# A change to a kernel

A Trainium2 kernel in raw Bass. Each change is traced through the code before it is run; then its result is given, and at the end why.

## The inputs

From the reference program:

~~~python
kernel_name = 'mk_seq_postln_d1_jaxref_r2_eff1e5'
_drawn_inputs = setup_inputs
def setup_inputs(seed: int=0):
    np.random.seed(seed)
    _w = jnp.asarray
    def _L0_attn_setup():
        import jax, jax.numpy as jnp
        import numpy as np
        import math
        NUM_RFS = 512
        DIM = 512
        OUT_DIM = 512
        B, S = (4, 1024)
        def _rfs(xw, ab, AB, gs):
            dot_products = jnp.einsum('...d,rd->...r', xw, ab[:, None] * gs)
            correction = (0.5 * jnp.sum(xw * xw, axis=-1))[..., None] * (ab * ab)
            return 1.0 / math.sqrt(NUM_RFS) * AB * jnp.exp(dot_products - correction)
        key = jax.random.key(seed)
        k1, k2, k3, k4 = jax.random.split(key, 4)
        x = jax.random.normal(k1, (B, S, DIM), dtype=jnp.float32) * 0.03
        input_weights = jax.random.normal(k2, (OUT_DIM, DIM), dtype=jnp.float32) * 0.03
        xis = jax.random.uniform(k3, (NUM_RFS,), dtype=jnp.float32) * 0.5
        proj_matrix = jax.random.normal(k4, (NUM_RFS, DIM), dtype=jnp.float32)
        return {'x': x, 'input_weights': input_weights, 'xis': xis, 'proj_matrix': proj_matrix}
    _L0_attn_in = _L0_attn_setup()
    def _L0_ffn_setup():
        import jax, jax.numpy as jnp
        import numpy as np
        INPUT_SIZE = 512
        OUTPUT_SIZE = 512
        key = jax.random.key(seed)
        kx, kt, kp, ktn, kpn = jax.random.split(key, 5)
        x = jax.random.normal(kx, (8, 1024, INPUT_SIZE), dtype=jnp.float32)
        theta = jax.random.normal(kt, (INPUT_SIZE, OUTPUT_SIZE), dtype=jnp.float32) * 0.02
        phi = jax.random.normal(kp, (INPUT_SIZE, OUTPUT_SIZE), dtype=jnp.float32) * 0.02
        theta_noise = jax.random.normal(ktn, (INPUT_SIZE, OUTPUT_SIZE), dtype=jnp.float32) * 0.01
        phi_noise = jax.random.normal(kpn, (INPUT_SIZE, OUTPUT_SIZE), dtype=jnp.float32) * 0.01
        return {'x': x, 'theta': theta, 'phi': phi, 'theta_noise': theta_noise, 'phi_noise': phi_noise}
    _L0_ffn_in = _L0_ffn_setup()
    _d = {'L0_attn_x': _L0_attn_in['x'], 'L0_attn_input_weights': _L0_attn_in['input_weights'], 'L0_attn_xis': _L0_attn_in['xis'], 'L0_attn_proj_matrix': _L0_attn_in['proj_matrix'], 'L0_ffn_theta': _L0_ffn_in['theta'], 'L0_ffn_phi': _L0_ffn_in['phi'], 'L0_ffn_theta_noise': _L0_ffn_in['theta_noise'], 'L0_ffn_phi_noise': _L0_ffn_in['phi_noise']}
    _x0 = _d['L0_attn_x']
    _d['L0_attn_x'] = jax.random.normal(jax.random.fold_in(jax.random.key(seed), 1), (4, 2048, 512), dtype=_x0.dtype)
    del _x0
    return _d
def setup_inputs(seed=0):
    import zlib
    import numpy as np
    out = dict(_drawn_inputs(seed))
    spreads = {}
    factors = {'L0_ffn_theta': 8.0, 'L0_ffn_theta_noise': 8.0}
    for name, (base, spread) in spreads.items():
        noise = np.random.default_rng([zlib.crc32(name.encode()), seed]).standard_normal(out[name].shape)
        drawn = base * np.exp(spread * noise) if base else spread * noise
        out[name] = jnp.asarray(drawn.astype(out[name].dtype))
    for name, factor in factors.items():
        out[name] = (out[name] * factor).astype(out[name].dtype)
    return out
~~~

## The kernel

This version passes the check below. Parts that the changes do not touch are left out, as marked.

~~~python
from contextlib import ExitStack
import numpy as np
import concourse.bass as bass
from concourse import mybir
P = 128
ALU = mybir.AluOpType
ACT = mybir.ActivationFunctionType
F32 = mybir.dt.float32
F32R = mybir.dt.float32r
EPS = 1e-5
TWO_PI_A = 6.28125
TWO_PI_B = float(np.float32(2 * np.pi - TWO_PI_A))
# ... lines 13 to 15 left out
def build(nc, xT, x, wT, xis, gsT, theta, phi, theta_noise, phi_noise, out):
    T, D = x.shape
    R = gsT.shape[1]
    O = wT.shape[1]
    B = 512
    NB = T // B
    C = D // P
    H = C // 2
    Q = H * P
    assert D == R == O == B == C * P and T % (2 * B) == 0 and NB >= 4
    xT_blocks = xT.rearrange("(c p) (b t) -> b p c t", p=P, t=B)
    x_blocks = x.rearrange("(b c p) d -> b p c d", p=P, c=C)
    out_tiles = out.rearrange("(b c p) d -> b c p d", p=P, c=C)
# ... lines 29 to 31 left out
    with ExitStack() as ctx:
        sb = lambda name, shape, dt=F32: ctx.enter_context(nc.sbuf_tensor(name, shape, dt))
# ... lines 34 to 38 left out
        sem = lambda name: ctx.enter_context(nc.semaphore(name))
# ... lines 40 to 56 left out
        parts = late.rearrange("p (q t i) d -> p q i t d", q=2, i=2)
        turned_squares = [late[:, 4 * p + 2:4 * p + 4] for p in range(2)]
        o_tile = sb("o_tile", [P, 2, D])
# ... lines 60 to 70 left out
        squares = [
            [expo[:, 0, :], expo[:, 1, :], late[:, 4, :], late[:, 5, :]],
            [o_tile[:, 0, :], o_tile[:, 1, :], late[:, 6, :], late[:, 7, :]],
# ... lines 74 to 90 left out
        stats2 = sb("stats2", [P, C, 6])
        mv2 = sb("mv2", [P, C, 2])
        var_eps2 = sb("var_eps2", [P, C])
        rstd2 = sb("rstd2", [P, C])
# ... lines 95 to 102 left out
        turn_ps = [bank(f"turn_ps{k}") for k in range(2)]
        token_ps = [bank(f"token_ps{k}") for k in range(4)]
        xis_loaded = sem("xis_loaded")
        gs_loaded = [sem(f"gs_loaded_{c}") for c in range(C)]
        wT_loaded = [sem(f"wT_loaded_{c}") for c in range(C)]
        theta_loaded = [sem(f"theta_loaded_{c}") for c in range(C)]
        noise_added = [sem(f"noise_added_{k}") for k in range(2 * C)]
        phi_loaded = [sem(f"phi_loaded_{c}") for c in range(C)]
        xT_loaded = sem("xT_loaded")
        x_loaded = [sem("x_loaded_even"), sem("x_loaded_odd")]
        norms_stored, norms_loaded = sem("norms_stored"), sem("norms_loaded")
        out_stored = [sem("out_stored_0"), sem("out_stored_1")]
        ones_made, squares_made = sem("ones_made"), sem("squares_made")
        squares_summed, block_squares_summed = sem("squares_summed"), sem("block_squares_summed")
        norm_done, norm_copied = sem("norm_done"), sem("norm_copied")
        ident_made, exponent_set, half_ab_made = sem("ident_made"), sem("exponent_set"), sem("half_ab_made")
        gs_hi_made, gs_lo_made = sem("gs_hi_made"), sem("gs_lo_made")
        wT_hi_made, wT_lo_made = sem("wT_hi_made"), sem("wT_lo_made")
        AB_made, W_scale_made = sem("AB_made"), sem("W_scale_made")
        W_hi_made, W_made = sem("W_hi_made"), sem("W_made")
        trig_step, turns_made = sem("trig_step"), sem("turns_made")
        angle_step, angle_made = sem("angle_step"), sem("angle_made")
        sine_made = sem("sine_made")
# ... lines 126 to 133 left out
        quarter_done, first_copied, joined = sem("quarter_done"), sem("first_copied"), sem("joined")
# ... lines 135 to 137 left out
        sumsq_done = sem("sumsq_done")
        columns_cleared, norms_turned = sem("columns_cleared"), sem("norms_turned")
        xT_hi_made, xT_lo_made = sem("xT_hi_made"), sem("xT_lo_made")
        project_done, expo_made, exp_done, F_made = sem("project_done"), sem("expo_made"), sem("exp_done"), sem("F_made")
        mix_done, y_made, stats_made, mv_made = sem("mix_done"), sem("y_made"), sem("stats_made"), sem("mv_made")
        var_made, rstd_made, z_made = sem("var_made"), sem("rstd_made"), sem("z_made")
        turn_done, zT_hi_made, zT_made = sem("turn_done"), sem("zT_hi_made"), sem("zT_made")
# ... lines 145 to 151 stand in the diff
        STORE_CREDIT = 16
        PHASE_ORDER = [(j, part) for j in range(C) for part in range(2)]
        PHASE_ORDER_FIRST = [(j, part) for part in range(2) for j in range(C)]
        PLAIN = 2
        QUARTER_ORDER = ["M1", "M6", "M7", "M5", "M2", "M4", "M3"]
# ... lines 157 to 163 stand in the diff
        HALF_SUMS = ["S1", "S2", "S3", "S4"]
        QUARTER_SUMS = ["T1", "T4", "T3", "T2"]
        SUMS_ORDER = ["T1", "T3", "T2", "T4"]
        def joins_done(b, p, order, *names):
            return 2 * JOINS * (b - PLAIN) + JOINS * p + JOIN_CREDIT + max(order.index(name) for name in names) + 1
        NORMS_ON_PE = 2
        norm_ps = [turn_ps[1], token_ps[0]]
# ... lines 171 to 173 left out
        QUARTER_PS = [
            {"M1": m1, "M6": token_ps[1], "M7": token_ps[2], "M5": token_ps[3], "M2": project_ps[0], "M4": project_ps[1], "M3": turn_ps[0]}
            for m1 in (token_ps[0], turn_ps[1])
        ]
        QUARTER_PS_LAST = {"M1": token_ps[0], "M6": token_ps[1], "M7": token_ps[2], "M5": token_ps[3],
                           "M2": token_ps[0], "M4": project_ps[0], "M3": project_ps[1]}
        block = ctx.enter_context(nc.Block())
        @block.sync
        def _(sp):
            def store_norms(q, k):
                sp.wait_ge(norms_turned, q - NORMS_ON_PE + 1)
                by_square = norms_dram[k].rearrange("(c s r) -> s c r", c=C, r=32)
                for s in range(P // 32):
                    sp.dma_start(by_square[s], norm_row[32 * s:32 * s + C, k, :]).then_inc(norms_stored, 16)
            def fetch_norms(q, k):
                sp.wait_ge(norms_stored, 64 * (q - NORMS_ON_PE + 1))
                sp.dma_start(norm_bc[:, k, :], norms_dram[k].partition_broadcast(P)).then_inc(norms_loaded, 16)
            def load_theta(c):
                sp.wait_ge(gs_lo_made, c + 1)
                sp.dma_start(theta_angle[:, c, :], by_chunk(theta)[:, c, :]).then_inc(theta_loaded[c], 16)
            def load_phi(c):
                sp.dma_start(phi_angle[:, c, :], by_chunk(phi)[:, c, :]).then_inc(phi_loaded[c], 16)
            def store_out(b, j):
                sp.wait_ge(out_made, C * b + j + 1)
                sp.dma_start(out_tiles[b][j], o_tile[:, j % 2, :]).then_inc(out_stored[j % 2], 16)
            def store_squares(b, p):
                sp.wait_ge(squares_turned, 2 * (b - PLAIN) + p + 1)
                rows = turned_dram[p].rearrange("(k r) (a t) -> a r k t", r=32, t=32)
                for a in range(P // 32):
                    src = turned_squares[p][32 * a:32 * a + 32].rearrange("r i (k t) -> r (i k) t", t=32)
                    sp.dma_start(rows[a], src).then_inc(squares_stored[p], 16)
            def fetch_halves(b, p):
                sp.wait_ge(squares_stored[p], 64 * (b - PLAIN + 1))
                first, second = turned_dram[p].rearrange("(i c q) n -> i q c n", i=2, q=P)
                place = lambda lo, hi: zT_raw[:, p, lo * Q:hi * Q].rearrange("q (c n) -> q c n", n=P)
                sp.dma_start(place(0, 2), first).then_inc(halves_landed[p], 16)
                sp.dma_start(place(6, 7), second[:, 0:H]).then_inc(halves_landed[p], 16)
                sp.dma_start(place(2, 3), second[:, H:C]).then_inc(halves_landed[p], 16)
            sp.sem_inc(out_stored[0], STORE_CREDIT)
            sp.sem_inc(out_stored[1], STORE_CREDIT)
            for c in range(C):
                sp.dma_start(gs_raw[:, c, :], by_chunk(gsT)[:, c, :]).then_inc(gs_loaded[c], 16)
                sp.dma_start(z[:, c, :], by_chunk(wT)[:, c, :]).then_inc(wT_loaded[c], 16)
            sp.dma_start(ab[:, :], xis.rearrange("(c p) -> p c", p=P),
                         allow_slow_non_contiguous=True).then_inc(xis_loaded, 16)
            sp.dma_start(xT_first, xT_blocks[0]).then_inc(xT_loaded, 16)
            for c in range(C):
                load_theta(c)
            sp.dma_start(x_tok[:, 1], x_blocks[1]).then_inc(x_loaded[1], 16)
            sp.wait_ge(xT_hi_made, 1)
            sp.dma_start(xT_second, xT_blocks[1]).then_inc(xT_loaded, 16)
            sp.dma_start(x_tok[:, 0], x_blocks[0]).then_inc(x_loaded[0], 16)
# ... lines 226 to 229 left out
            def step(b, slot, ahead, first=False, moved=False):
                if moved:
                    store_squares(b, 0)
                if not first:
                    store_out(b - 1, 0)
                    store_out(b - 1, 1)
# ... lines 236 to 239 left out
                if ahead:
                    sp.wait_ge(y_made, C * (b + 1))
                    sp.dma_start(x_tok[:, slot], x_blocks[b + 2]).then_inc(x_loaded[slot], 16)
                    sp.wait_ge(project_done, C * (b + 3))
                    sp.dma_start(xT_raw[:, :, :], xT_blocks[b + 2]).then_inc(xT_loaded, 16)
                if not first:
                    store_out(b - 1, 2)
                    store_out(b - 1, 3)
# ... lines 248 to 251 left out
            sp.wait_ge(y_made, C * 2)
            sp.dma_start(x_tok[:, 1], x_blocks[3]).then_inc(x_loaded[1], 16)
            sp.wait_ge(project_done, C * 4)
            sp.dma_start(xT_raw[:, :, :], xT_blocks[3]).then_inc(xT_loaded, 16)
            for j in range(C):
                store_out(0, j)
            store_norms(4, 0)
            fetch_norms(4, 0)
            with sp.Fori(1, NB // 2 - 1) as pair:
                for slot in range(2):
# ... lines 262 to 269 stand in the diff
            for k in range(2):
                sp.wait_ge(out_stored[k], STORE_CREDIT + 16 * NB * C // 2)
        @block.gpsimd
        def _(pool):
            pool.memset(norm_col[:, :, :], 0.0).then_inc(columns_cleared, 1)
            pool.memset(neg_half[:, :], -0.5).then_inc(exponent_set, 1)
            pool.memset(eps[:, :], EPS).then_inc(exponent_set, 1)
            pool.memset(minus_one[:, :], -1.0).then_inc(exponent_set, 1)
            pool.memset(ones[:, :], 1.0).then_inc(ones_made, 1)
            pool.memset(ident[:, :], 0.0).then_inc(ident_made, 1)
            pool.wait_ge(ident_made, 1)
            pool.affine_select(out=ident[:, :], in_=ident[:, :], compare_op=ALU.not_equal, fill=1.0,
                               base=0, pattern=[[-1, P]], channel_multiplier=1).then_inc(ident_made, 1)
# ... lines 283 to 285 left out
            def add_noise(buf, c, noise, loaded, n):
                pool.wait_ge(loaded[c], 16)
                pool.dma_start(buf[:, c, :], by_chunk(noise)[:, c, :], accum_op=ALU.add).then_inc(noise_added[n + c], 16)
            steps = 0
            def count_turns(angles, whole_turns, c, n, offset):
# ... lines 291 to 293 left out
                if offset:
                    pool.tensor_scalar(angle, angle, offset, 1.0, ALU.add, ALU.mult).then_inc(trig_step, 1)
                    steps += 1
                    pool.wait_ge(trig_step, steps)
                pool.tensor_scalar(turns, angle, 1.0 / (2 * np.pi), ROUNDER, ALU.mult, ALU.add).then_inc(trig_step, 1)
                steps += 1
                pool.wait_ge(trig_step, steps)
                pool.tensor_scalar(turns, turns, -ROUNDER, -TWO_PI_A, ALU.add, ALU.mult).then_inc(trig_step, 1)
                steps += 1
                pool.wait_ge(trig_step, steps)
                pool.tensor_tensor(angle, angle, turns, ALU.add).then_inc(turns_made, 1)
# ... lines 305 to 310 left out
            def inverse_root(b, j, mv_ready, moments, shift, shifted, shifted_made, root, root_made):
                n = C * b + j + 1
                pool.wait_ge(mv_ready, n)
                pool.tensor_tensor(shifted[:, j:j + 1], moments[:, j, 1:2], shift, ALU.add).then_inc(shifted_made, 1)
# ... lines 315 to 318 left out
            def root2(b, j, shift):
                inverse_root(b, j, mv2_made, mv2, shift, var_eps2, var2_made, rstd2, rstd2_made)
            def make_damp(b):
                pool.wait_ge(mv_made, C * (b + 1))
                pool.tensor_tensor(damp[:, :], mv[:, :, 1], eps[:, :], ALU.add).then_inc(damp_made, 1)
                pool.wait_ge(damp_made, 2 * b - 1)
                pool.tensor_tensor(damp[:, :], damp[:, :], eps[:, :], ALU.mult).then_inc(damp_made, 1)
            def sum_chunks(k, raw):
                pool.wait_ge(sine_made, 4 * C)
                pool.tensor_tensor(chunk_sums[k], raw[:, 0:H, :], raw[:, H:C, :], ALU.add).then_inc(chunk_sums_made, 1)
                pool.wait_ge(chunk_sums_made, 2 * k + 1)
                pool.tensor_tensor(chunk_sums[k][:, 0, :], chunk_sums[k][:, 0, :], chunk_sums[k][:, 1, :],
                                   ALU.add).then_inc(chunk_sums_made, 1)
# ... lines 332 to 336 left out
            def pair_sum(b, p):
                pool.wait_ge(square_done, 2 * C * b + C * p + C + SQUARE_CREDIT)
                pool.tensor_tensor(parts[:, p, :, 0, :], parts[:, p, :, 0, :], parts[:, p, :, 1, :], ALU.add).then_inc(sum_made, 2)
            def pair_residual2(b, p):
                pool.wait_ge(mag_made, C * b + 2 * p + 2)
                pool.tensor_tensor(parts[:, p, :, 0, :], z[:, 2 * p:2 * p + 2, :], parts[:, p, :, 0, :], ALU.add).then_inc(y2_made, 2)
            def pair_scale2(b, p):
                n = C * b + 2 * p + 2
                both = slice(2 * p, 2 * p + 2)
                pool.wait_ge(mv2_made, n)
                pool.wait_ge(damp_made, 2 * b)
                pool.tensor_tensor(var_eps2[:, both], mv2[:, both, 1], damp[:, both], ALU.add).then_inc(var2_made, 2)
                pool.tensor_tensor(neg_mean2[:, both], mv2[:, both, 0], minus_one[:, :], ALU.mult).then_inc(neg_mean2_made, 2)
                pool.wait_ge(var2_made, n)
                pool.tensor_tensor(rstd2[:, both], var_eps2[:, both], neg_half[:, :], ALU.pow).then_inc(rstd2_made, 2)
                pool.wait_ge(rstd2_made, n)
                pool.wait_ge(neg_mean2_made, n - C)
                pool.tensor_tensor(shift2[:, both], neg_mean2[:, both], rstd2[:, both], ALU.mult).then_inc(shift2_made, 2)
# ... lines 355 to 367 left out
                root2(0, j, eps[:, 0:1])
            make_damp(1)
            pair_sum(1, 0)
            pair_residual2(1, 0)
            def step(b):
                pair_sum(b - 1, 1)
                pair_scale2(b - 1, 0)
                pair_scale2(b - 1, 1)
# ... lines 376 to 387 stand in the diff
        @block.scalar
        def _(act):
            act.sem_inc(square_done, SQUARE_CREDIT)
            def sum_square(q, j, slot, k):
                n = C * (q - NORMS_ON_PE) + j
                if not (isinstance(q, int) and n == 0):
                    act.wait_ge(sumsq_done, n)
                nc.scalar.activation(unused[:, :], x_tok[:, slot, j, :], ACT.Square,
                                     accum_out=norm_col[:, k, j:j + 1]).then_inc(sumsq_done, 1)
            def square_columns(q, c, src):
                nc.scalar.activation(squares[q][c], src[:, c, :], ACT.Square).then_inc(squares_made, 1)
# ... lines 399 to 429 left out
            for n, (q, j) in enumerate(FIRST_EXPONENTS):
# ... lines 431 to 451 left out
            def first_step():
# ... lines 453 to 455 left out
                def square(j, part):
                    act.wait_ge(phase_done, PHASE_ORDER_FIRST.index((j, part)) + 1)
                    nc.scalar.activation((re2_first, im2_first)[part][:, j, :], first_phase_ps[part][j][:, :],
                                         ACT.Square).then_inc(square_done, 1)
                def magnitude(j):
                    act.wait_ge(sum_made, j + 1)
                    nc.scalar.activation(mag_first[:, j, :], re2_first[:, j, :], ACT.Sqrt).then_inc(mag_made, 1)
# ... lines 463 to 497 left out
            def pair_roots(b, p):
                act.wait_ge(sum_made, C * b + 2 * p + 2)
                nc.scalar.activation(parts[:, p, :, 0, :], parts[:, p, :, 0, :], ACT.Sqrt).then_inc(mag_made, 2)
            def norm2(b, j):
                p, i = j // 2, j % 2
                act.wait_ge(shift2_made, C * (b - 1) + j + 1)
                act.wait_ge(out_stored[i], 32 * b + 16 * p + STORE_CREDIT)
                nc.scalar.activation(o_tile[:, i, :], parts[:, p, i, 0, :], ACT.Identity, scale=rstd2[:, j:j + 1],
                                     bias=shift2[:, j:j + 1]).then_inc(out_made, 1)
            def second_step():
# ... lines 508 to 530 left out
                def square(j, part):
                    use = 2 * j + part
                    if j >= 2:
                        act.wait_ge(out_made, 2 * part + (j - 2) + 1)
                    act.wait_ge(phase_done, 2 * C * b + use + 1)
                    nc.scalar.activation(parts[:, j // 2, j % 2, part, :], token_ps[use % 4][:, :],
                                         ACT.Square).then_inc(square_done, 1)
# ... lines 538 to 560 left out
                pair_roots(b, 0)
                square(3, 0)
                square(3, 1)
            def step(b, pair, slot, more, ahead):
                s = b - PLAIN
                order = QUARTER_ORDER if more else QUARTER_ORDER_LAST
                join_order = JOIN_ORDER if more else JOIN_ORDER_LAST
# ... lines 568 to 570 left out
                def round_first(p):
                    act.wait_ge(turn_done, C * PLAIN + 2 * p + 1)
                    nc.scalar.activation(zT_hi[:, p, 0:2 * Q], turn_ps[0][:, :], ACT.Copy).then_inc(halves_hi_made, 1)
                def round_second(p):
                    act.wait_ge(turn_done, C * PLAIN + 2 * p + 2)
# ... lines 576 to 581 left out
                def copy_first(p):
                    act.wait_ge(quarter_done, 2 * QUARTERS * s + QUARTERS * p + order.index("M1") + 1)
                    from_bank = (QUARTER_PS[p] if more else QUARTER_PS_LAST)["M1"]
                    nc.scalar.activation(parts[:, p, 0, 0, :], from_bank[:, :], ACT.Copy).then_inc(first_copied, 1)
                def square_tile(p, i):
                    act.wait_ge(joined, joins_done(b, p, join_order, *(("C11", "C12"), ("C21", "C22"))[i]))
                    nc.scalar.activation(parts[:, p, i, :, :], parts[:, p, i, :, :], ACT.Square).then_inc(square_done, 2)
                def load_table(function):
                    nc.scalar.activation(table_sink[:, :], ab[:, 0:1], function)
                pair_roots(b - 1, 1)
                norm2(b - 1, 0)
                norm2(b - 1, 1)
                if more:
                    load_table(ACT.Exp)
                    norm2(b - 1, 2)
                    norm2(b - 1, 3)
# ... lines 598 to 606 left out
                    load_table(ACT.Sqrt)
# ... lines 608 to 610 left out
                            sum_square(b + 3, j, slot, 1 - slot)
                        act.wait_ge(xT_loaded, 16 * (b + 3))
                        round_columns(0)
                        round_columns(1)
                    copy_first(1)
                    square_tile(0, 1)
                    square_tile(0, 0)
                    pair_roots(b, 0)
# ... lines 619 to 624 stand in the diff
                round_half_sums(0)
                norm2(b - 1, 2)
                norm2(b - 1, 3)
                round_first(1)
                round_second(1)
                round_half_sums(1)
# ... lines 631 to 644 stand in the diff
                for slot in range(2):
# ... lines 646 to 656 stand in the diff
            def project_part(o, c, j, rhs_hi, rhs_lo):
                cols = slice(j * P, (j + 1) * P)
                nc.tensor.matmul(o, gs_hi[:, c, cols], rhs_hi[:, c, :], start=(c == 0), stop=False)
                nc.tensor.matmul(o, gs_hi[:, c, cols], rhs_lo[:, c, :], start=False, stop=False)
                return nc.tensor.matmul(o, gs_lo[:, c, cols], rhs_hi[:, c, :], start=False, stop=(c == C - 1))
            def project(j, bank):
                for c in range(C):
# ... lines 664 to 683 left out
            def sum_norms(q):
                nc.tensor.matmul(norm_ps[q][:, :], ones[:, :], squares[q][0], start=True, stop=True).then_inc(norm_done, 1)
# ... lines 686 to 720 left out
            def turn(b, j):
                pe.wait_ge(y_made, C * b + j + 1)
                if j >= 2:
                    pe.wait_ge(half_sums_made, 8 * (b - PLAIN) + 4)
# ... lines 725 to 731 left out
            def first_step():
# ... lines 733 to 741 left out
                for j in range(C):
                    pe.wait_ge(square_done, SQUARE_CREDIT - C + j + 1)
# ... lines 744 to 750 left out
                for part, js in ((0, range(C)), (1, range(2)), (1, (2,)), (1, (3,))):
                    made = (cos_made, sin_made)[part]
                    for c in range(C):
                        pe.wait_ge(made, c + 1)
# ... lines 755 to 762 left out
            def second_step():
                b = 1
                pe.wait_ge(F_made, C * (b + 1))
                for j in range(C):
                    pe.wait_ge(square_done, 2 * C * b + SQUARE_CREDIT - C + j + 1)
# ... lines 768 to 779 left out
                for j, part in PHASE_ORDER:
# ... lines 781 to 785 left out
                    else:
                        pe.wait_ge(square_done, 2 * C * b + SQUARE_CREDIT + use - 3)
# ... lines 788 to 805 left out
            def pair_products(b, p):
                s = b - PLAIN
                o = lambda name: QUARTER_PS[p][name][:, :]
                for name in QUARTER_ORDER:
# ... lines 810 to 816 left out
                    if name == "M6":
# ... lines 818 to 820 left out
                        else:
                            pe.wait_ge(joined, joins_done(b, 0, JOIN_ORDER, "U"))
                        quarter_product(o(name), half_sum(p, "S2"), quarter_sum("T2"))
                    if name == "M7":
                        if p == 0:
                            pe.wait_ge(y_made, C * b + 3)
                        else:
                            pe.wait_ge(joined, joins_done(b, 0, JOIN_ORDER, "V"))
                        quarter_product(o(name), half_sum(p, "S3"), quarter_sum("T3"))
                    if name == "M5":
                        if p == 0:
                            pe.wait_ge(y_made, C * b + 4)
                        else:
                            pe.wait_ge(joined, joins_done(b, 0, JOIN_ORDER, "W", "C22"))
                        quarter_product(o(name), half_sum(p, "S1"), quarter_sum("T1"))
                    if name == "M2":
                        if p == 0:
                            pe.wait_ge(expo_made, C * (b + 2) + 1)
                        else:
                            pe.wait_ge(joined, joins_done(b, 0, JOIN_ORDER, "C11"))
                        quarter_product(o(name), half(p, 1), quarter(cos_hi, cos_lo, H))
                    if name == "M4":
                        if p == 0:
                            pe.wait_ge(expo_made, C * (b + 2) + 2)
                        else:
                            pe.wait_ge(joined, joins_done(b, 0, JOIN_ORDER, "C21"))
                        quarter_product(o(name), half(p, 2), quarter_sum("T4"))
                    if name == "M3":
                        if p == 0:
                            pe.wait_ge(expo_made, C * (b + 2) + 3)
                        else:
                            pe.wait_ge(joined, joins_done(b, 0, JOIN_ORDER, "C12"))
                        quarter_product(o(name), half_sum(p, "S4"), quarter(low_sin_hi, low_sin_lo, 0))
            def last_pair_products(b, p):
                s = b - PLAIN
                o = lambda name: QUARTER_PS_LAST[name][:, :]
                for name in QUARTER_ORDER_LAST:
                    if name == "M1":
# ... lines 859 to 861 left out
                        else:
                            pe.wait_ge(joined, joins_done(b, 0, JOIN_ORDER_LAST, "C11"))
                        quarter_product(o(name), half(p, 0), quarter(cos_hi, cos_lo, 0))
                    if name == "M6":
# ... lines 866 to 868 left out
                        else:
                            pe.wait_ge(joined, joins_done(b, 0, JOIN_ORDER_LAST, "U"))
                        quarter_product(o(name), half_sum(p, "S2"), quarter_sum("T2"))
                    if name == "M7":
                        if p == 0:
                            pe.wait_ge(y_made, C * b + 3)
                        else:
                            pe.wait_ge(joined, joins_done(b, 0, JOIN_ORDER_LAST, "V"))
                        quarter_product(o(name), half_sum(p, "S3"), quarter_sum("T3"))
                    if name == "M5":
                        if p == 0:
                            pe.wait_ge(y_made, C * b + 4)
                        else:
                            pe.wait_ge(joined, joins_done(b, 0, JOIN_ORDER_LAST, "W", "C22"))
# ... lines 883 to 889 left out
                    if name == "M4":
                        pe.wait_ge(halves_lo_made, 2 * MOVED + 2 * p + 2)
                        if p == 1:
                            pe.wait_ge(joined, joins_done(b, 0, JOIN_ORDER_LAST, "C21"))
                        quarter_product(o(name), half(p, 2), quarter_sum("T4"))
                    if name == "M3":
                        if p == 1:
                            pe.wait_ge(joined, joins_done(b, 0, JOIN_ORDER_LAST, "C12"))
                        quarter_product(o(name), half_sum(p, "S4"), quarter(low_sin_hi, low_sin_lo, 0))
            BEFORE_MIX = [("U",), ("U",), ("V",), ("W", "C22")]
            BEFORE_PROJECT = [("C11",), ("C21",), ("C12",), ("C12",)]
            def step(b, behind_plain=False):
                pe.wait_ge(F_made, C * (b + 1))
                for j in range(C):
                    if behind_plain:
                        pe.wait_ge(square_done, 2 * C * b + SQUARE_CREDIT - C + j + 1)
                    else:
                        pe.wait_ge(joined, joins_done(b - 1, 1, JOIN_ORDER, *BEFORE_MIX[j]))
                    mix(b, j)
                pe.wait_ge(xT_lo_made, C * (b + 2))
                for j in range(C):
                    if not behind_plain:
                        pe.wait_ge(joined, joins_done(b - 1, 1, JOIN_ORDER, *BEFORE_PROJECT[j]))
# ... lines 913 to 917 left out
            def last_step(b):
                pe.wait_ge(F_made, C * (b + 1))
                for j in range(C - 1):
                    pe.wait_ge(joined, joins_done(b - 1, 1, JOIN_ORDER, *BEFORE_MIX[j]))
                    mix(b, j)
                pe.wait_ge(joined, joins_done(b - 1, 1, JOIN_ORDER, "C12"))
# ... lines 924 to 930 left out
            step(PLAIN, behind_plain=True)
            with pe.Fori(PLAIN + 1, NB - 1) as b:
                step(b)
            last_step(NB - 1)
        @block.vector
        def _(dve):
            dve.sem_inc(zT_made, TURN_CREDIT)
            tt, ts, stt = nc.vector.tensor_tensor, nc.vector.tensor_scalar, nc.vector.scalar_tensor_tensor
            def lower(dst, whole, hi):
                return tt(dst, whole, hi.bitcast(F32), ALU.subtract)
            def exponent(n, j, k, bank, to):
                dve.wait_ge(project_done, n + 1)
                stt(out=expo[:, to, :], in0=norm_bc[:, k, :], scalar=neg_half_ab[:, j:j + 1],
                    in1=bank[:, :], op0=ALU.mult, op1=ALU.add).then_inc(expo_made, 1)
# ... lines 945 to 953 left out
            a = squares[0]
            dve.wait_ge(squares_made, 2)
            tt(a[0], a[0], a[1], ALU.add).then_inc(squares_summed, 1)
            dve.wait_ge(squares_made, C)
            tt(a[2], a[2], a[3], ALU.add).then_inc(squares_summed, 1)
            dve.wait_ge(squares_summed, 2)
            tt(a[0], a[0], a[2], ALU.add).then_inc(squares_summed, 1)
# ... lines 961 to 973 left out
            a = squares[1]
            dve.wait_ge(squares_made, C + 2)
            tt(a[0], a[0], a[1], ALU.add).then_inc(block_squares_summed, 1)
            dve.wait_ge(squares_made, 2 * C)
            tt(a[2], a[2], a[3], ALU.add).then_inc(block_squares_summed, 1)
            first_banks = [token_ps, project_ps + turn_ps]
            for n, (q, j) in enumerate(FIRST_EXPONENTS):
                dve.wait_ge(norm_copied, q + 1)
                exponent(C * q + j, j, q, first_banks[q][j], n % 2)
                if n == 1:
                    dve.wait_ge(block_squares_summed, 2)
                    tt(a[0], a[0], a[2], ALU.add).then_inc(block_squares_summed, 1)
# ... lines 986 to 993 left out
            def reduce_angle(angles, whole_turns, c, n):
                nonlocal steps
                dve.wait_ge(turns_made, n + c + 1)
                stt(out=angles[:, c, :], in0=whole_turns[:, c, :], scalar=TWO_PI_B / TWO_PI_A, in1=angles[:, c, :],
                    op0=ALU.mult, op1=ALU.add).then_inc(angle_step, 1)
# ... lines 999 to 1013 left out
            def halves(n, j, src, src_made, st, st_made):
                dve.wait_ge(src_made, n)
                nc.vector.bn_stats(st[:, j, :], src).then_inc(st_made, 1)
            def moments(j, st, m, m_made):
                nc.vector.bn_aggr(m[:, j, :], st[:, j, :]).then_inc(m_made, 1)
            def normalise(n, j, dst, src, root_made, m, root, dst_made):
                dve.wait_ge(root_made, n)
                ts(dst, src, m[:, j, 0:1], root[:, j:j + 1], ALU.subtract, ALU.mult).then_inc(dst_made, 1)
            def first_residual2(j):
                dve.wait_ge(mag_made, j + 1)
                tt(mag_first[:, j, :], z[:, j, :], mag_first[:, j, :], ALU.add).then_inc(y2_made, 1)
            def first_stats2(j):
                halves(j + 1, j, mag_first[:, j, :], y2_made, stats2, stats2_made)
            def first_moments2(j):
                dve.wait_ge(stats2_made, j + 1)
                moments(j, stats2, mv2, mv2_made)
            def first_norm2(j):
                dve.wait_ge(out_stored[j % 2], 16 * (j // 2) + STORE_CREDIT)
                normalise(j + 1, j, o_tile[:, j % 2, :], mag_first[:, j, :], rstd2_made, mv2, rstd2, out_made)
            def residual1(b, slot, j):
                dve.wait_ge(mix_done, C * b + j + 1)
                tt(z[:, j, :], token_ps[j][:, :], x_tok[:, slot, j, :], ALU.add).then_inc(y_made, 1)
# ... lines 1036 to 1039 left out
            def moments1(j):
                moments(j, stats, mv, mv_made)
            def plain_norm1(b, j):
                normalise(C * b + j + 1, j, z[:, j, :], z[:, j, :], rstd_made, mv, rstd, z_made)
# ... lines 1044 to 1050 left out
            def pair_stats2(b, p, i):
                dve.wait_ge(y2_made, C * b + 2 * p + 2)
                nc.vector.bn_stats(stats2[:, 2 * p + i, :], parts[:, p, i, 0, :]).then_inc(stats2_made, 1)
            def pair_stats2_made(b, p):
                dve.wait_ge(stats2_made, C * b + 2 * p + 2)
            def pair_moments2(p):
                for i in range(2):
                    moments(2 * p + i, stats2, mv2, mv2_made)
# ... lines 1059 to 1066 left out
            def first_step():
# ... lines 1068 to 1119 left out
                def add_squares(j):
                    dve.wait_ge(square_done, C + j + 1 + SQUARE_CREDIT)
                    tt(re2_first[:, j, :], re2_first[:, j, :], im2_first[:, j, :], ALU.add).then_inc(sum_made, 1)
# ... lines 1123 to 1128 left out
            def second_step():
                b, slot = 1, 1
                dve.wait_ge(x_loaded[slot], 16)
                dve.wait_ge(y2_made, 1)
# ... lines 1133 to 1137 left out
                dve.wait_ge(y2_made, 2)
# ... lines 1139 to 1141 left out
                dve.wait_ge(y2_made, 3)
# ... lines 1143 to 1147 left out
                dve.wait_ge(y2_made, 4)
# ... lines 1149 to 1181 left out
                tt(T1, upper_sin, upper_cos, ALU.subtract).then_inc(sums_made, 1)
                dve.wait_ge(sums_made, 1)
                tt(T3, lower_sin, upper_sin, ALU.subtract).then_inc(sums_made, 1)
# ... lines 1185 to 1187 left out
                tt(T2, lower_sin, T1, ALU.subtract).then_inc(sums_made, 1)
                dve.wait_ge(sums_made, 3)
                tt(T4, lower_cos, T2, ALU.subtract).then_inc(sums_made, 1)
# ... lines 1191 to 1208 left out
                pair_stats2(b, 0, 0)
            def pair_residual2(b, p):
                dve.wait_ge(mag_made, C * b + 2 * p + 2)
                tt(parts[:, p, :, 0, :], z[:, 2 * p:2 * p + 2, :], parts[:, p, :, 0, :], ALU.add).then_inc(y2_made, 2)
            def step(b, pair, slot, more, ahead):
                s = b - PLAIN
                order = QUARTER_ORDER if more else QUARTER_ORDER_LAST
                join_order = JOIN_ORDER if more else JOIN_ORDER_LAST
# ... lines 1217 to 1220 left out
                def sum_halves(p, A11, A12, A21, A22):
                    n = 8 * s + 4 * p
                    S1, S2, S3, S4 = [zT_raw[:, p, (3 + k) * Q:(4 + k) * Q] for k in range(4)]
                    tt(S1, A22, A21, ALU.add).then_inc(half_sums_made, 1)
                    tt(S3, A11, A21, ALU.subtract).then_inc(half_sums_made, 1)
                    dve.wait_ge(half_sums_made, n + 1)
                    tt(S2, S1, A11, ALU.subtract).then_inc(half_sums_made, 1)
                    dve.wait_ge(half_sums_made, n + 3)
                    tt(S4, A12, S2, ALU.subtract).then_inc(half_sums_made, 1)
# ... lines 1230 to 1249 left out
                def joins(p, name):
                    dve.wait_ge(joined, joins_done(b, p, join_order, name))
                def product(p, name):
                    return (QUARTER_PS[p] if more else QUARTER_PS_LAST)[name][:, :]
                def join_u(p):
                    dve.wait_ge(first_copied, 2 * s + p + 1)
                    after(p, "M6")
                    tt(parts[:, p, 0, 1, :], product(p, "M6"), parts[:, p, 0, 0, :], ALU.add).then_inc(joined, 1)
                def join_v(p):
                    dve.wait_ge(out_made, C * (b - 1) + 2 * p + 2)
                    after(p, "M7")
                    joins(p, "U")
                    tt(parts[:, p, 1, 0, :], product(p, "M7"), parts[:, p, 0, 1, :], ALU.add).then_inc(joined, 1)
                def join_w(p):
                    after(p, "M5")
                    tt(parts[:, p, 0, 1, :], product(p, "M5"), parts[:, p, 0, 1, :], ALU.add).then_inc(joined, 1)
                def join_c11(p):
                    after(p, "M2")
                    tt(parts[:, p, 0, 0, :], product(p, "M2"), parts[:, p, 0, 0, :], ALU.add).then_inc(joined, 1)
                def join_c12(p):
                    after(p, "M3")
                    joins(p, "W")
# ... lines 1272 to 1282 stand in the diff
                residual1(b, slot, 0)
                pair_moments2(0)
                stats1(b, 0)
                stats1_made(b, 0)
                residual1(b, slot, 1)
                moments1(0)
                if more:
                    turn_squares(0)
                    pair_residual2(b - 1, 1)
                    pair_stats2(b - 1, 1, 0)
                    residual1(b, slot, 2)
                    pair_stats2(b - 1, 1, 1)
                    pair_stats2_made(b - 1, 1)
                    stats1(b, 1)
                    pair_moments2(1)
# ... lines 1298 to 1325 left out
                    join_c21(0)
# ... lines 1327 to 1336 left out
                    join_c21(1)
                    join_c12(1)
                    pair_stats2(b, 0, 0)
# ... lines 1340 to 1344 left out
                pair_stats2(b - 1, 1, 0)
                pair_stats2(b - 1, 1, 1)
                pair_stats2_made(b - 1, 1)
                residual1(b, slot, 2)
                pair_moments2(1)
# ... lines 1350 to 1355 left out
                stats1(b, 3)
                stats1_made(b, 3)
                moments1(3)
                half_sums(0)
                split_half_sums(0)
                split_first(1)
                split_second(1)
                join_u(0)
# ... lines 1364 to 1381 stand in the diff
                for slot in range(2):
# ... lines 1383 to 1405 stand in the diff
    x = np.asarray(inputs["L0_attn_x"])
    tokens = x.reshape(-1, x.shape[-1])
    w = np.asarray(inputs["L0_attn_input_weights"])
    gs = np.asarray(inputs["L0_attn_proj_matrix"])
    laid = {
        "xT": tokens.T, "x": tokens, "wT": w.T, "xis": inputs["L0_attn_xis"], "gsT": gs.T,
        "theta": inputs["L0_ffn_theta"], "phi": inputs["L0_ffn_phi"],
# ... lines 1413 to 1424 left out
~~~

## The check

Each version is built for the chip and then run in the instruction-level simulator with its race detector on. The run must end, and the outputs must be finite and agree with the reference within bounds. A version can fail by a data race, a semaphore race, a deadlock, NaN or inf, wrong values, a read of memory that it has not written, or a refusal by the build. The simulator fills memory that was never written with NaN and refuses most reads of bytes that still belong to an earlier tile.

## Change 1, to the kernel above

~~~diff
--- before.py
+++ after.py
@@ -145,7 +145,7 @@
         phase_done, square_done, sum_made, mag_made = sem("phase_done"), sem("square_done"), sem("sum_made"), sem("mag_made")
         y2_made, stats2_made, mv2_made = sem("y2_made"), sem("stats2_made"), sem("mv2_made")
         var2_made, rstd2_made, out_made = sem("var2_made"), sem("rstd2_made"), sem("out_made")
-        last_residual_made, last_out_made = sem("last_residual_made"), sem("last_out_made")
+        last_sum_made, last_residual_made, last_out_made = sem("last_sum_made"), sem("last_residual_made"), sem("last_out_made")
         WARM_UP = 8
         TURN_CREDIT = 2
         SQUARE_CREDIT = 2 * C
@@ -157,7 +157,7 @@
         QUARTER_ORDER_LAST = ["M1", "M4", "M2", "M6", "M7", "M5", "M3"]
         QUARTERS = len(QUARTER_ORDER)
         JOIN_ORDER = ["U", "V", "C22", "W", "C11", "C21", "C12"]
-        JOIN_ORDER_LAST = ["U", "C11", "V", "C22", "C21", "W", "C12"]
+        JOIN_ORDER_LAST = ["U", "C11", "V", "C21", "C22", "W", "C12"]
         JOINS = len(JOIN_ORDER)
         JOIN_CREDIT = 3
         MOVED = NB - 1 - PLAIN
@@ -262,8 +262,6 @@
                     step(pair * 2 + slot, slot, True, moved=True)
             for slot in range(2):
                 step(NB - 2 + slot, slot, False, moved=(slot == 0))
-            store_out(NB - 1, 0)
-            store_out(NB - 1, 1)
             for i in range(2):
                 sp.wait_ge(last_out_made, i + 1)
                 sp.dma_start(out_tiles[NB - 1][2 + i], z[:, i, :]).then_inc(out_stored[i], 16)
@@ -376,12 +374,19 @@
                 make_damp(b)
                 pair_sum(b, 0)
                 pair_residual2(b, 0)
-            with pool.Fori(PLAIN, NB) as b:
+            with pool.Fori(PLAIN, NB - 1) as b:
                 step(b)
-            pool.wait_ge(square_done, 2 * C * NB + SQUARE_CREDIT - 1)
-            pool.tensor_tensor(parts[:, 1, 1, 0, :], parts[:, 1, 1, 0, :], parts[:, 1, 1, 1, :], ALU.add).then_inc(sum_made, 1)
-            pool.wait_ge(mag_made, C * NB - 1)
-            pool.tensor_tensor(parts[:, 1, 1, 0, :], z[:, 3, :], parts[:, 1, 1, 0, :], ALU.add).then_inc(last_residual_made, 1)
+            def last_sum(n, squares, p, i):
+                pool.wait_ge(square_done, 2 * C * (NB - 1) + SQUARE_CREDIT + squares)
+                pool.tensor_tensor(parts[:, p, i, 0, :], parts[:, p, i, 0, :], parts[:, p, i, 1, :], ALU.add).then_inc(last_sum_made, 1)
+            pair_sum(NB - 2, 1)
+            pair_scale2(NB - 2, 0)
+            pair_scale2(NB - 2, 1)
+            make_damp(NB - 1)
+            last_sum(1, 2, 0, 1)
+            pool.wait_ge(mag_made, C * (NB - 1) + 2)
+            pool.tensor_tensor(parts[:, 0, 0, 0, :], z[:, 0, :], parts[:, 0, 0, 0, :], ALU.add).then_inc(last_residual_made, 1)
+            last_sum(2, 7, 1, 1)
             pair_scale2(NB - 1, 0)
             root2(NB - 1, 2, damp[:, 2:3])
             root2(NB - 1, 3, damp[:, 3:4])
@@ -619,6 +624,9 @@
                     square_tile(1, 1)
                     square_tile(1, 0)
                     return
+                def root_tile(p, i, made, n):
+                    act.wait_ge(made, n)
+                    nc.scalar.activation(parts[:, p, i, 0, :], parts[:, p, i, 0, :], ACT.Sqrt).then_inc(mag_made, 1)
                 round_first(0)
                 round_second(0)
                 copy_first(0)
@@ -631,14 +639,17 @@
                 square_tile(0, 1)
                 copy_first(1)
                 square_tile(0, 0)
-                pair_roots(b, 0)
+                root_tile(0, 1, last_sum_made, 1)
+                root_tile(0, 0, sum_made, C * b + 1)
                 def square_part(name, i, part):
                     act.wait_ge(joined, joins_done(b, 1, join_order, name))
                     nc.scalar.activation(parts[:, 1, i, part, :], parts[:, 1, i, part, :], ACT.Square).then_inc(square_done, 1)
                 square_part("C11", 0, 0)
-                square_part("C22", 1, 1)
-                square_part("C21", 1, 0)
+                square_part("C21", 1, 1)
+                square_part("C22", 1, 0)
                 square_part("C12", 0, 1)
+                root_tile(1, 1, last_sum_made, 2)
+                root_tile(1, 0, sum_made, C * b + 2)
             first_step()
             second_step()
             with act.Fori(1, NB // 2 - 1) as pair:
@@ -646,11 +657,10 @@
                     step(pair * 2 + slot, pair, slot, True, True)
             step(NB - 2, NB // 2 - 1, 0, True, False)
             step(NB - 1, NB // 2 - 1, 1, False, False)
-            for n, i in enumerate((1, 0)):
-                act.wait_ge(sum_made, C * NB - 1 + n)
-                nc.scalar.activation(parts[:, 1, i, 0, :], parts[:, 1, i, 0, :], ACT.Sqrt).then_inc(mag_made, 1)
-            norm2(NB - 1, 0)
-            norm2(NB - 1, 1)
+            for j in range(2):
+                norm2(NB - 1, j)
+                act.wait_ge(out_made, C * (NB - 1) + j + 1)
+                act.dma_start(out_tiles[NB - 1][j], o_tile[:, j, :]).then_inc(out_stored[j], 16)
         @block.tensor
         def _(pe):
             pe.sem_inc(joined, JOIN_CREDIT)
@@ -1272,11 +1282,21 @@
                     tt(parts[:, p, 0, 1, :], product(p, "M3"), parts[:, p, 0, 1, :], ALU.add).then_inc(joined, 1)
                 def join_c21(p):
                     after(p, "M4")
-                    tt(parts[:, p, 1, 0, :], product(p, "M4"), parts[:, p, 1, 0, :], ALU.add).then_inc(joined, 1)
+                    joins(p, "V")
+                    tt(parts[:, p, 1, 0 if more else 1, :], product(p, "M4"), parts[:, p, 1, 0, :], ALU.add).then_inc(joined, 1)
                 def join_c22(p):
                     after(p, "M5")
-                    joins(p, "V")
-                    tt(parts[:, p, 1, 1, :], product(p, "M5"), parts[:, p, 1, 0, :], ALU.add).then_inc(joined, 1)
+                    joins(p, "V" if more else "C21")
+                    tt(parts[:, p, 1, 1 if more else 0, :], product(p, "M5"), parts[:, p, 1, 0, :], ALU.add).then_inc(joined, 1)
+                def sum_tile(p, squares):
+                    dve.wait_ge(square_done, 2 * C * b + SQUARE_CREDIT + squares)
+                    tt(parts[:, p, 0, 0, :], parts[:, p, 0, 0, :], parts[:, p, 0, 1, :], ALU.add).then_inc(sum_made, 1)
+                def residual_tile(p, i, n):
+                    dve.wait_ge(mag_made, n)
+                    tt(parts[:, p, i, 0, :], z[:, 2 * p + i, :], parts[:, p, i, 0, :], ALU.add).then_inc(y2_made, 1)
+                def stats_tile(j, made, n):
+                    dve.wait_ge(made, n)
+                    nc.vector.bn_stats(stats2[:, j, :], parts[:, j // 2, j % 2, 0, :]).then_inc(stats2_made, 1)
                 dve.wait_ge(x_loaded[slot], 16 * (pair + 1))
                 pair_stats2(b - 1, 0, 1)
                 pair_stats2_made(b - 1, 0)
@@ -1364,18 +1384,34 @@
                 join_c11(0)
                 half_sums(1)
                 join_v(0)
+                join_c21(0)
                 join_c22(0)
-                join_c21(0)
                 join_w(0)
                 join_c12(0)
                 split_half_sums(1)
+                sum_tile(0, 4)
+                residual_tile(0, 1, C * b + 1)
+                stats_tile(1, y2_made, C * b + 1)
                 join_u(1)
                 join_c11(1)
                 join_v(1)
+                join_c21(1)
                 join_c22(1)
-                join_c21(1)
                 join_w(1)
                 join_c12(1)
+                stats_tile(0, last_residual_made, 1)
+                sum_tile(1, 8)
+                dve.wait_ge(stats2_made, C * b + 2)
+                moments(0, stats2, mv2, mv2_made)
+                moments(1, stats2, mv2, mv2_made)
+                residual_tile(1, 1, C * b + 3)
+                residual_tile(1, 0, C * b + 4)
+                for i in range(2):
+                    stats_tile(2 + i, y2_made, C * b + 3)
+                    dve.wait_ge(stats2_made, C * b + 3 + i)
+                    moments(2 + i, stats2, mv2, mv2_made)
+                for i in range(2):
+                    normalise(C * b + 3 + i, 2 + i, z[:, i, :], parts[:, 1, i, 0, :], rstd2_made, mv2, rstd2, last_out_made)
             first_step()
             second_step()
             with dve.Fori(1, NB // 2 - 1) as pair:
@@ -1383,23 +1419,6 @@
                     step(pair * 2 + slot, pair, slot, True, True)
             step(NB - 2, NB // 2 - 1, 0, True, False)
             step(NB - 1, NB // 2 - 1, 1, False, False)
-            b, n = NB - 1, C * NB - 2
-            pair_stats2(b, 0, 0)
-            dve.wait_ge(sum_made, C * NB - 1)
-            dve.wait_ge(square_done, 2 * C * NB + SQUARE_CREDIT)
-            tt(parts[:, 1, 0, 0, :], parts[:, 1, 0, 0, :], parts[:, 1, 0, 1, :], ALU.add).then_inc(sum_made, 1)
-            pair_stats2(b, 0, 1)
-            pair_stats2_made(b, 0)
-            pair_moments2(0)
-            dve.wait_ge(mag_made, C * NB)
-            tt(parts[:, 1, 0, 0, :], z[:, 2, :], parts[:, 1, 0, 0, :], ALU.add).then_inc(y2_made, 1)
-            for i in range(2):
-                dve.wait_ge(*((y2_made, n + 1), (last_residual_made, 1))[i])
-                nc.vector.bn_stats(stats2[:, 2 + i, :], parts[:, 1, i, 0, :]).then_inc(stats2_made, 1)
-                dve.wait_ge(stats2_made, n + i + 1)
-                moments(2 + i, stats2, mv2, mv2_made)
-            for i in range(2):
-                normalise(n + i + 1, 2 + i, z[:, i, :], parts[:, 1, i, 0, :], rstd2_made, mv2, rstd2, last_out_made)
 def kernel(**inputs):
     import concourse.bacc as _bacc
     from concourse.bass_utils import run_bass_kernel_spmd as _run
~~~

### Trace

1. The diff, in order.
 - Adds semaphore `last_sum_made`.
 - `JOIN_ORDER_LAST` becomes U, C11, V, C21, C22, W, C12.
 - SP loses `store_out(NB - 1, 0)` and `store_out(NB - 1, 1)` before the two `z` stores, which count on `out_stored[i]`.
 - Pool: the loop ends at `NB - 1`, and the last trip is unrolled with `last_sum` and a one-tile residual.
 - ACT: `root_tile` replaces pair roots in the last step, the square parts of C21/C22 swap, and ACT issues two output DMAs on `out_stored[j]`.
 - DVE: C21/C22 swap places in `parts[:, p, 1, :]` in the last step, and tile-wise sums, residuals and statistics move into it.

2. Joins. Is each index consistent with issue? DVE issues U, C11, V, C21, C22, W, C12 for both p, matching the new list. In the last step C21 writes slot 1 from V in slot 0, after `joins(p, "V")`. C22 then overwrites slot 0 after `joins(p, "C21")`, so V is read by C21 before it is lost. With `more`, C21 still works in place on slot 0, and its added V wait is index 1 of JOIN_ORDER, before C21. Slot 1's old content is also safe, because `join_v` waits for `out_made` of the previous block's tiles.

3. PSUM reuse. M4 uses `project_ps[0]`; for p = 1 PE waits for `joins_done(b, 0, JOIN_ORDER_LAST, "C21")`, now index 3, which is the join that reads M4. M5 waits for the larger of W and C22, which is W at index 5. M1, M6, M7 and M3 wait for C11, U, V and C12. Every wait is by name, so it follows the reorder. M2's lines are left out and not in the diff.

4. Square counts, with C = 4, b = NB - 1 and base 8b + 8. ACT squares tile (0,1) to +2, tile (0,0) to +4, then C11, C21, C22, C12 to +5, +6, +7, +8. `last_sum(1, 2, 0, 1)` needs +2: tile (0,1) is first. `sum_tile(0, 4)` needs +4: tile (0,0) is second. `last_sum(2, 7, 1, 1)` needs C21 in (1,1) and C22 in (1,0), both done at +7. `sum_tile(1, 8)` needs C12. ACT is a strict FIFO, so the four counts name the right squares.

5. Roots and residuals.
 - `sum_made` stands at 4b after Pool's `pair_sum(NB - 2, 1)`, and DVE raises it to 4b+1 and 4b+2, which `root_tile(0, 0)` and `root_tile(1, 0)` wait for. Pool's increment precedes, through `pair_roots(b - 1, 1)` on ACT.
 - `mag_made` goes 4b+1 for (0,1), 4b+2 for (0,0), 4b+3 for (1,1), 4b+4 for (1,0). The consumers ask for exactly these.
 - `y2_made`: 4b+1 after (0,1), then 4b+2 and 4b+3; the tile (0,0) uses `last_residual_made`. The waits 4b+1 and 4b+3 agree.

6. Statistics and scale. `stats2_made` reaches 4b+2 before moments 0 and 1, then 4b+3 and 4b+4. `mv2_made` 4b+2 lets `pair_scale2(NB - 1, 0)` run; 4b+3 and 4b+4 serve the two `root2` calls. `rstd2_made` 4b+3 and 4b+4 release the two normalisations. Is `mv2` overwritten while Pool still reads the previous block? DVE first waits for `last_residual_made`, after Pool passed `var2_made` and `neg_mean2_made` waits of `pair_scale2(NB - 2, ...)`. That closes it.

7. Deadlock. DVE's `residual_tile(0, 1, ...)` waits for ACT, which first runs `copy_first(1)` and `square_tile(0, 0)`. These need M1 of p = 1, whose bank wait is C11 of p = 0, and `split_first(1)`; DVE issued both earlier. Pool's `make_damp(NB - 1)` needs `moments1(3)`, also earlier. ACT's square parts come after `root_tile(0, 0)`, which needs `sum_tile(0, 4)`, before DVE's p = 1 joins. No cycle.

8. Buffers at the tail. `normalise` writes `z[:, 0, :]`, last read by Pool's residual, and DVE waited on `last_residual_made`. `z[:, 1, :]` was read by DVE itself, with `y2_made` awaited by `stats_tile(1)`. ACT's DMA waits for `out_made` at 4b + j + 1 before reading `o_tile`. The final total is 16 + 32·NB per `out_stored`: two stores per parity per block. It agrees.

9. What did the removed SP stores order? Each held SP at `sp.wait_ge(out_made, C * b + j + 1)`. So formerly a `z` store was issued only after `norm2(NB - 1, 0)` and `norm2(NB - 1, 1)` had passed their waits. Those waits are `act.wait_ge(out_stored[i], 32 * b + 16 * p + STORE_CREDIT)`, with b = NB - 1 and p = 0: 32(NB - 1) + 16. Reaching it is meant to say that credit 16 and all stores through block NB - 2 have landed, store (NB - 2, 2) for i = 0 and (NB - 2, 3) for i = 1 being the last.

10. Can another increment meet that wait now? The `z` store adds 16 to the same `out_stored[i]` and waits only for `last_out_made`. That comes from DVE's normalise, behind Pool's `root2(NB - 1, 2, ...)`, behind DVE moments, behind `mag_made` from `root_tile(1, 0)`. ACT's `norm2(NB - 1, 0)` follows `root_tile(1, 0)`, and nothing in that chain waits for it. So the `z` increment and the ACT wait are unordered. Numbers with NB = 16 (8192 tokens): the wait is 496; before store (14, 2) completes the count is 480; either that store or the `z` store brings it to 496.

11. Does SP's issue order close this? Store (NB - 2, 2) is issued before the `z` store, but the Trainium skill's page on DMA states that completion is not FIFO per issuing engine, and that two DMAs in flight on one semaphore can let a wait pass before the earlier one has landed. No printed line waits for store (NB - 2, 2) or (NB - 2, 3) apart from these very norm2 waits; `norm2(NB - 2, 2)` waits only for store (NB - 2, 0). If the wait passed early, ACT would overwrite `o_tile` while the store reads it. The suspicion stands.

12. Weighing. Arithmetic, counts, banks and progress agree. In an ordinary run the old stores land microseconds before the tail, so values should be right. The fault is that a wait on `out_stored` can be met by two different increments once the SP waits on `out_made` went with the removed stores. The forecast is a report of a semaphore race there; the remaining doubt is whether the detector treats same-queue DMA completions as ordered.

Verdict before the run: it fails with a semaphore race (chance of passing: 27 in 100).

### Result

The version failed with a semaphore race.

~~~text
SemaphoreRace: SP (I-343) increments semaphore 130:out_stored_0 from 512 to 528 and is not ordered after Activation (I-1224)'s wait for it >= 496, which can be met by SP (I-339) (incremented it to 496) and also by this update: on hardware the wait may pass after either.
~~~

## Trying a fix

Step 10 found it. I-343 is the `z[:, 0, :]` store, adding the last 16 to `out_stored_0` (512 to 528); I-1224 is the wait of `norm2(NB - 1, 0)` for 496. Parity 1 has the same slip. Each `z` store needs its tile's `out_made`, as the removed stores supplied.

~~~diff
--- before.py
+++ after.py
@@ -264,4 +264,5 @@
                 step(NB - 2 + slot, slot, False, moved=(slot == 0))
             for i in range(2):
+                sp.wait_ge(out_made, C * (NB - 1) + i + 1)
                 sp.wait_ge(last_out_made, i + 1)
                 sp.dma_start(out_tiles[NB - 1][2 + i], z[:, i, :]).then_inc(out_stored[i], 16)
~~~

With `NB = 16`, the new waits are for 61 and 62, which only the last block's `norm2` calls supply, each after its own `out_stored` wait. The `z` increments are then ordered behind both waits. Neither `norm2` needs a `z` store, so no cycle appears, and the totals stay at 528. The remaining risk is a separate race in the moved tail arithmetic that this report hid. Chance of passing: 88 in 100.

The patched version passed the check.

The run confirms that `out_made` at 61 and 62 orders the `z` increments behind both norm2 waits, and the check found no other fault behind the report. It tested the parities together, so neither alone, and the patched version was not run on a chip. This cures the fault. The `out_made` that a `z` store needs is not that of its own tile, as the try put it: the store of tile `2 + i` now also waits for `norm2(NB - 1, i)`, which makes tile `i`. A separate semaphore for the `z` stores, with its own final wait, would avoid that extra wait.

## Why change 1 failed

The deciding rule for a wait for at least a count: an increment that a wait did not count, but that can also meet it in place of one it counted, is safe only when ordered after that wait or after the increments it counted. Before the change, `store_out(NB - 1, 0)` and `store_out(NB - 1, 1)` held SP at `out_made`, behind both norm2 waits.

A chip is exposed too: increments from the `z` store could fill the count before store (14, 2) lands, and ACT would overwrite `o_tile` under it.

The trace in hindsight. The forecast was right, and steps 9 and 10 decided it. Step 11 is false at "No printed line waits for store (NB - 2, 2) or (NB - 2, 3) apart from these very norm2 waits": SP's final wait for 528 also covers both, though only after the `z` stores are issued. Step 12's "microseconds before the tail" is a guess. Step 3 left M2 open on left-out lines. The result settles step 12's doubt: the checker does not take SP's issue order as ordering these increments. The patched version passed, which agrees with the trace's finding no other fault.

To carry over. When a store is moved to another queue, check which waits left with it: later DMAs that increment the same semaphore must still be ordered after every threshold wait that they could meet but that does not count them, or after the increments that this wait counts.
